# A change to a kernel

A Trainium2 kernel in Tile for eight cores. Each change is traced through the code before it is run; then its result is given, and at the end why.

## The inputs

From the reference program:

~~~python
kernel_name = 'mk_xattn_ffn_d1_seqx_r2_3bedf5'
~~~

The reference program's inputs, by name, type and shape, before any split over the cores:

~~~text
x: bfloat16 [4, 2048, 512]
ctx_1024: bfloat16 [4, 154, 512]
L0_xattn_Wq: bfloat16 [512, 1024]
L0_xattn_Wkv: bfloat16 [512, 2048]
L0_xattn_Wout: bfloat16 [1024, 512]
L0_xattn_bout: bfloat16 [512]
L0_ffn_w1: bfloat16 [2048, 512]
L0_ffn_b1: bfloat16 [2048]
L0_ffn_w2: bfloat16 [512, 2048]
L0_ffn_b2: bfloat16 [512]
L0_ffn_gamma: bfloat16 [512]
L0_ffn_beta: bfloat16 [512]
~~~

## The kernel

This version passes the check below.

~~~python
import contextlib
import concourse.bass as bass
from concourse import mybir
from concourse.libnrt import PhysicalAddress, get_dma_mask_from_physical, logical_to_physical_core_id
from concourse.masks import make_identity
F32 = mybir.dt.float32
BF = mybir.dt.bfloat16
FP16 = mybir.dt.float16
I16 = mybir.dt.int16
ALU = mybir.AluOpType
ACT = mybir.ActivationFunctionType
AX = mybir.AxisListType
D, HID, CTX, INNER = 512, 2048, 154, 1024
HALF = CTX // 2
EPS = 1e-5
GROUP = 256
KD = D // 128
KH = HID // 128
KI = INNER // 128
RANKS = [list(range(8))]
def phys_of(arm, logical):
    return logical_to_physical_core_id(logical, arm.node_id_4, trn_type="TRN2")
def input_shard_spec():
    b = ("core_a", "core_b")
    c = ("core_a", "core_b", "hbm")
    return {
        "x": (b, "hbm", None),
        "ctx_1024": (b, None, None),
        "L0_ffn_w1": (c, None),
        "L0_ffn_w2": (None, c),
    }
def kernel(tc, ins, outs):
    nc = tc.nc
    x, ctx = ins["x"], ins["ctx_1024"]
    wkv, wout, bout = ins["L0_xattn_Wkv"], ins["L0_xattn_Wout"], ins["L0_xattn_bout"]
    w1, b1, w2, b2 = ins["L0_ffn_w1"], ins["L0_ffn_b1"], ins["L0_ffn_w2"], ins["L0_ffn_b2"]
    gamma, beta = ins["L0_ffn_gamma"], ins["L0_ffn_beta"]
    out = outs[0][:, :, :].rearrange("b (h s) n -> (b h) s n", h=2)
    with contextlib.ExitStack() as es:
        P = lambda name, bufs=1, **k: es.enter_context(tc.tile_pool(name=name, bufs=bufs, **k))
        const = P("const")
        work = P("work", 2)
        grp = P("grp", 2)
        ps = P("ps", 1, space=bass.MemoryType.PSUM)
        pro_stack = contextlib.ExitStack()
        pro = pro_stack.enter_context(tc.tile_pool(name="pro", bufs=1))
        es.enter_context(tc.manual_schedule(engines={mybir.EngineType.Pool, mybir.EngineType.DVE, mybir.EngineType.PE}))
        w1s = pro.tile([128, 2, D], BF, name="w1s")
        nc.sync.dma_start(out=w1s[:], in_=w1[:, :].rearrange("(s p) n -> p s n", p=128))
        w2s = pro.tile([128, KD, 256], BF, name="w2s")
        ca = pro.tile([128, 2, D], BF, name="ca")
        nc.sync.dma_start(out=ca[0:HALF, :, :], in_=ctx[0, :, :].rearrange("(t p) n -> p t n", t=2))
        rows = const.tile([1, 4, D], BF, name="rows")
        b1r = const.tile([KH, 128], BF, name="b1r")
        for i, v in enumerate((bout, gamma, beta, b2)):
            nc.sync.dma_start(out=rows[:, i, :], in_=v[None, :])
        nc.sync.dma_start(out=b1r[:], in_=b1[:].rearrange("(t p) -> t p", p=128))
        wv = [pro.tile([128, KD, 512], BF, name=f"wv{i}") for i in range(2)]
        wo = [pro.tile([128, 4, D], BF, name=f"wo{i}") for i in range(2)]
        for i in range(2):
            nc.sync.dma_start(out=wv[i][:], in_=wkv[:, INNER + 512 * i : INNER + 512 * (i + 1)].rearrange("(k p) n -> p k n", p=128))
        order = (1, 2, 3, 0)
        xs = {g: const.tile([128, 2, D], BF, name=f"xs{g}") for g in order}
        def load_x(g, eng):
            return eng.dma_start(out=xs[g][:], in_=x[0, g * 256 : (g + 1) * 256, :].rearrange("(t p) n -> p t n", t=2))
        ident = const.tile([128, 128], BF, name="ident")
        make_identity(nc, ident[:])
        ones = const.tile([128, 128], F32, name="ones")
        nc.vector.memset(ones[:], 1.0)
        ones_bf = const.tile([128, 128], BF, name="ones_bf")
        nc.vector.memset(ones_bf[:], 1.0)
        nhalf = const.tile([128, 2], F32, name="nhalf")
        nc.vector.memset(nhalf[:], -0.5)
        warm = const.tile([128, 2], F32, name="warm")
        nc.scalar.activation(out=warm[:], in_=nhalf[:], func=ACT.Gelu)
        tab = const.tile([128, 3], F32, name="tab")
        nc.vector.memset(tab[:, 0:1], 1.0)
        nc.vector.memset(tab[:, 1:2], 0.0)
        nc.vector.memset(tab[:, 2:3], 1.0)
        flags = pro.tile([128, 2], F32, name="flags")
        half = nc.gpsimd.partition_id() % 2
        nc.gpsimd.tensor_copy(out=flags[:], in_=tab[:, bass.ds(half, 2)])
        stat = const.tile([128, 2, 8], F32, name="stat")
        w1q = const.tile([128, 2, 8, D], BF, name="w1q")
        w2q = const.tile([128, 2, 8, D], BF, name="w2q")
        part = const.tile([128, 2], F32, name="part")
        junk = pro.tile([128, 2, D], BF, name="junk")
        mcol = const.tile([128, 2], F32, name="mcol")
        sw = const.tile([128, 2], F32, name="sw")
        w1o = pro.tile([128, 2, KD, 128], BF, name="w1o")
        w2o = pro.tile([128, 2, KD, 128], BF, name="w2o")
        gb = const.tile([128, D], FP16, name="gb")
        bb = const.tile([128, D], FP16, name="bb")
        b2b = const.tile([128, D], BF, name="b2b")
        b1c = const.tile([128, KH], F32, name="b1c")
        tot = const.tile([128, 2], F32, name="tot")
        wp = [None, None]
        w2c = w2s[:].rearrange("p k (s n) -> p s k n", s=2)
        wn = (w1s[:].rearrange("p s (k n) -> p s k n", k=KD), w2c)
        wo_, wq_ = (w1o, w2o), (w1q, w2q)
        def reach(i):
            nc.scalar.activation(out=junk[:], in_=(w1s, w2s)[i][:].rearrange("p a b -> p (a b)").rearrange("p (a b) -> p a b", a=2), func=ACT.Abs, accum_out=part[:, i : i + 1])
            inc = cc.remote_dma_broadcast_einops(stat[:, i], part[:, i : i + 1], remote_sem=cc.sems[3 * i], repeat="R p f -> S p (R f)")
            cc.wait_inc(cc.sems[3 * i], inc, acquire=[stat[:, i]])
        def turn(i):
            wp[i] = ps.tile([128, 2, KD, 128], BF, name="wp", tag="z", bufs=3)
            for s in range(2):
                for k in range(KD):
                    nc.tensor.transpose(wp[i][:, s, k, :], wn[i][:, s, k, :], ident[:])
        def total(i):
            mp = ps.tile([128, 8], F32, name="mp", tag="mi", bufs=1)
            nc.tensor.matmul(mp[:], ones[:], stat[:, i], start=True, stop=True)
            nc.vector.tensor_reduce(out=tot[:, i : i + 1], in_=mp[:], axis=AX.X, op=ALU.add)
            nc.vector.tensor_scalar(out=mcol[:, i : i + 1], in0=tot[:, i : i + 1], scalar1=1.0 / (D * HID), scalar2=EPS, op0=ALU.mult, op1=ALU.max)
            nc.vector.reciprocal(out=sw[:, i : i + 1], in_=mcol[:, i : i + 1])
        def ternary(i):
            waits = []
            wi = [work.tile([128, KD, 128], I16, name="wi") for _ in range(2)]
            for s in range(2):
                nc.vector.tensor_scalar(out=wi[s][:], in0=wp[i][:, s], scalar1=sw[:, i : i + 1], scalar2=-1.0, op0=ALU.mult, op1=ALU.max)
            for s in range(2):
                nc.vector.tensor_scalar(out=wo_[i][:, s], in0=wi[s][:], scalar1=1.0, scalar2=None, op0=ALU.min)
                inc = cc.remote_dma_broadcast_einops(wq_[i][:, s], wo_[i][:, s].rearrange("p a b -> p (a b)"), remote_sem=cc.sems[1 + 3 * i + s], repeat="R p f -> S p R f")
                waits.append((1 + 3 * i + s, inc, wq_[i][:, s]))
            for k, inc, dst in waits:
                cc.wait_inc(cc.sems[k], inc, acquire=[dst])
        weights = contextlib.ExitStack()
        cc = weights.enter_context(tc.collective(replica_groups=RANKS, shared_outs=[stat[:], w1q[:], w2q[:]], sems=6))
        reach(0)
        turn(0)
        mt = ps.tile([128, KD], F32, name="mt", tag="o", bufs=2)
        for k in range(KD):
            for t in range(2):
                nc.tensor.matmul(mt[:, k : k + 1], ca[0:HALF, t, k * 128 : (k + 1) * 128], ones_bf[0:HALF, 0:1], start=t == 0, stop=t == 1)
        ct = pro.tile([128, KD, CTX + 1], BF, name="ct")
        nc.vector.tensor_scalar(out=ct[:, :, CTX], in0=mt[:], scalar1=1.0 / CTX, scalar2=None, op0=ALU.mult)
        cp = [ps.tile([128, KD, 80], BF, name=f"cp{t}", tag="tr", bufs=2) for t in range(2)]
        for t in range(2):
            for k in range(KD):
                nc.tensor.transpose(cp[t][:, k, 0:HALF], ca[0:HALF, t, k * 128 : (k + 1) * 128], ident[:HALF, :HALF])
        m0 = pro.tile([128, KD], F32, name="m0")
        nc.vector.tensor_scalar(out=m0[:], in0=ct[:, :, CTX], scalar1=flags[:, 1:2], scalar2=None, op0=ALU.mult)
        for t in range(2):
            nc.vector.scalar_tensor_tensor(
                out=ct[:, :, t * HALF : (t + 1) * HALF], in0=cp[t][:, :, 0:HALF], scalar=flags[:, 0:1],
                in1=m0[:].unsqueeze(2).to_broadcast([128, KD, HALF]), op0=ALU.mult, op1=ALU.add)
        for i, dst in ((1, gb), (2, bb), (3, b2b)):
            pt = ps.tile([128, D], F32, name="pt", tag="o", bufs=2)
            nc.tensor.matmul(pt[:], ones_bf[0:1, :], rows[:, i, :], start=True, stop=True)
            cpy = nc.scalar.copy(out=dst[:], in_=pt[:])
            if i == 1:
                with tc.issue_after(cpy.ins):
                    for i in range(2):
                        nc.scalar.dma_start(out=wo[i][:], in_=wout[512 * i : 512 * (i + 1), :].rearrange("(k p) n -> p k n", p=128))
                    load_x(order[0], nc.scalar)
                    nc.scalar.dma_start(out=w2s[:], in_=w2[:, :].rearrange("(o p) n -> p o n", p=128))
                    load_x(order[1], nc.scalar)
        b1p = ps.tile([128, KH], BF, name="b1p", tag="mi", bufs=1)
        nc.tensor.transpose(b1p[:], b1r[:], ident[:KH, :KH])
        nc.scalar.copy(out=b1c[:], in_=b1p[:])
        vt = pro.tile([128, KI, 256], BF, name="vt")
        def values(q):
            vp = ps.tile([128, 2, CTX + 1], F32, name="vp", tag="tr", bufs=2)
            for j in range(2):
                n = q * 2 + j
                for k in range(KD):
                    nc.tensor.matmul(vp[:, j, :], wv[n // 4][:, k, (n % 4) * 128 : (n % 4 + 1) * 128], ct[:, k, :], start=k == 0, stop=k == KD - 1)
            nc.scalar.copy(out=vt[:, q * 2 : q * 2 + 2, 0 : CTX + 1], in_=vp[:])
        values(0)
        values(1)
        total(0)
        values(2)
        values(3)
        ternary(0)
        for g in order[2:]:
            load_x(g, nc.gpsimd)
        nc.vector.tensor_copy(out=vt[:, :, CTX + 1 : 256], in_=vt[:, :, CTX : CTX + 1].to_broadcast([128, KI, 255 - CTX]))
        up = ps.tile([128, D], F32, name="up", tag="o", bufs=2)
        nc.tensor.matmul(up[:], ones_bf[0:1, :], rows[:, 0, :], start=True, stop=False)
        for n in range(KI):
            nc.tensor.matmul(up[:], vt[:, n, CTX : CTX + 1].to_broadcast([128, 128]), wo[n // 4][:, n % 4, :], start=False, stop=n == KI - 1)
        ub = const.tile([128, D], F32, name="ub")
        ub2 = const.tile([128, D], F32, name="ub2")
        us = const.tile([128, 2, D], F32, name="us")
        def special(t):
            uq = ps.tile([128, D], F32, name="uq", tag=("tr", "z")[t], bufs=(2, 3)[t])
            nc.tensor.matmul(uq[:], ones_bf[0:1, :], rows[:, 0, :], start=True, stop=False)
            for n in range(KI):
                nc.tensor.matmul(uq[:], vt[:, n, t * 128 : (t + 1) * 128], wo[n // 4][:, n % 4, :], start=False, stop=n == KI - 1)
            return uq
        hq, xb = {}, {}
        def residual(g):
            if g == order[0]:
                nc.gpsimd.tensor_tensor(out=ub2[:], in0=ub[:], in1=b2b[:], op=ALU.add)
            if g == 0:
                for t in range(2):
                    nc.gpsimd.tensor_tensor(out=us[:, t, :], in0=us[:, t, :], in1=b2b[:], op=ALU.add)
            xb[g] = grp.tile([128, 2, D], F32, name="xb", bufs=2)
            for t in range(2):
                nc.gpsimd.tensor_tensor(out=xb[g][:, t, :], in0=xs[g][:, t, :], in1=us[:, t, :] if g == 0 else ub2[:], op=ALU.add)
        def norm(g):
            T = range(2)
            first = g == order[0]
            x1 = work.tile([128, 2, D], F32, name="x1")
            def x1_(t):
                u = us[:, t, :] if g == 0 else up[:] if first else ub[:]
                (nc.vector if first else nc.gpsimd).tensor_tensor(out=x1[:, t, :], in0=xs[g][:, t, :], in1=u, op=ALU.add)
            st = work.tile([128, 2, 6], F32, name="st")
            mv = work.tile([128, 2, 2], F32, name="mv")
            vv = work.tile([128, 2], F32, name="vv")
            r = work.tile([128, 2], F32, name="r")
            nmr = work.tile([128, 2], F32, name="nmr")
            xh = work.tile([128, 2, D], FP16, name="xh")
            y = work.tile([128, 2, D], FP16, name="y")
            h = work.tile([128, 2, D], FP16, name="h")
            mx = work.tile([128, 2], F32, name="mx")
            inv = work.tile([128, 2], F32, name="inv")
            s = work.tile([128, 2], F32, name="s")
            qi = work.tile([128, 2, D], I16, name="qi")
            hd = work.tile([128, 2, D], BF, name="hd")
            cols = [slice(t, t + 1) for t in T]
            def bn_(c):
                for t in c:
                    nc.vector.bn_stats(out=st[:, t, :], in_=x1[:, t, :])
                for t in c:
                    nc.vector.bn_aggr(out=mv[:, t, :], in_=st[:, t, :])
                c = slice(c[0], c[-1] + 1)
                nc.vector.tensor_scalar(out=vv[:, c], in0=mv[:, c, 1], scalar1=1.0 + EPS, scalar2=EPS * EPS, op0=ALU.mult, op1=ALU.add)
                nc.gpsimd.tensor_tensor(out=r[:, c], in0=vv[:, c], in1=nhalf[:, c], op=ALU.pow)
            def xh_(c):
                d = slice(c[0], c[-1] + 1)
                nc.vector.scalar_tensor_tensor(out=nmr[:, d], in0=mv[:, d, 0], scalar=-1.0, in1=r[:, d], op0=ALU.mult, op1=ALU.mult)
                for t in c:
                    nc.scalar.activation(out=xh[:, t, :], in_=x1[:, t, :], func=ACT.Identity, bias=nmr[:, cols[t]], scale=r[:, cols[t]])
            if first:
                x1_(0)
                bn_([0])
                x1_(1)
                bn_([1])
                yield
                yield
                xh_([0])
                xh_([1])
            else:
                for t in T:
                    x1_(t)
                yield
                bn_([0, 1])
                yield
                xh_([0, 1])
            yield
            def y_(t):
                nc.vector.tensor_tensor(out=y[:, t, :], in0=xh[:, t, :], in1=gb[:], op=ALU.mult)
            def h_(t):
                nc.vector.tensor_tensor(out=h[:, t, :], in0=y[:, t, :], in1=bb[:], op=ALU.add)
            def mx_(t):
                nc.vector.tensor_reduce(out=mx[:, cols[t]], in_=h[:, t, :], axis=AX.X, op=ALU.max, apply_absolute_value=True)
            def inv_(t):
                nc.vector.tensor_scalar(out=inv[:, cols[t]], in0=mx[:, cols[t]], scalar1=EPS, scalar2=1.0 / 127.0, op0=ALU.max, op1=ALU.mult)
            def s_(t):
                nc.vector.reciprocal(out=s[:, cols[t]], in_=inv[:, cols[t]])
            def qi_(t):
                nc.vector.tensor_scalar(out=qi[:, t, :], in0=h[:, t, :], scalar1=s[:, cols[t]], scalar2=127.0, op0=ALU.mult, op1=ALU.min)
            def hd_(t):
                nc.vector.tensor_scalar(out=hd[:, t, :], in0=qi[:, t, :], scalar1=inv[:, cols[t]], scalar2=None, op0=ALU.mult)
            for f, t in ((y_, 0), (h_, 0), (mx_, 0), (y_, 1), (inv_, 0), (h_, 1), (s_, 0), (mx_, 1), (qi_, 0), (inv_, 1), (hd_, 0), (s_, 1), (qi_, 1), (hd_, 1)):
                f(t)
            yield hd
        def to_channels(g, hd):
            hq[g] = grp.tile([128, KD, GROUP], BF, name="hq", bufs=2)
            for t in range(2):
                tp = ps.tile([128, KD, 128], BF, name="tp", tag="tr", bufs=2)
                for k in range(KD):
                    nc.tensor.transpose(tp[:, k, :], hd[:, t, k * 128 : (k + 1) * 128], ident[:])
                nc.scalar.copy(out=hq[g][:, :, t * 128 : (t + 1) * 128], in_=tp[:])
        def layer1(g, hooks):
            G = grp.tile([128, KH, GROUP], BF, name="G")
            for i in range(KH):
                z = ps.tile([128, D], F32, name="z", tag="z", bufs=3)[:, 0:GROUP]
                s, r = i // 8, i % 8
                j = 2 * r + s
                for k in range(KD):
                    nc.tensor.matmul(z, w1q[:, s, r, k * 128 : (k + 1) * 128], hq[g][:, k, :], start=k == 0, stop=k == KD - 1)
                nc.scalar.activation(out=G[:, i, :], in_=z, func=ACT.Gelu, bias=b1c[:, j : j + 1], scale=mcol[:, 0:1])
                hooks.get(i, lambda: None)()
            return G
        class Quant:
            def __init__(self, G):
                self.G = G
                self.acc = work.tile([128, 4, GROUP], BF, name="acc")
            def partial(self, c):
                ab = self.acc if c == 0 else work.tile([128, 4, GROUP], BF, name="ab")
                nc.vector.tensor_scalar(out=ab[:].bitcast(I16), in0=self.G[:, c * 4 : c * 4 + 4, :].bitcast(I16), scalar1=0x7FFF, scalar2=None, op0=ALU.bitwise_and)
                if c:
                    nc.vector.tensor_tensor(out=self.acc[:], in0=self.acc[:], in1=ab[:], op=ALU.max)
            def fold(self):
                acc = self.acc
                nc.vector.tensor_tensor(out=acc[:, 0:2, :], in0=acc[:, 0:2, :], in1=acc[:, 2:4, :], op=ALU.max)
                nc.vector.tensor_tensor(out=acc[:, 0, :], in0=acc[:, 0, :], in1=acc[:, 1, :], op=ALU.max)
            def rowmax(self):
                ap_ = ps.tile([128, 2, 128], BF, name="ap_", tag="mi", bufs=1)
                for i in range(2):
                    nc.tensor.transpose(ap_[:, i, :], self.acc[:, 0, i * 128 : (i + 1) * 128], ident[:])
                m2 = work.tile([128, 2], F32, name="m2")
                nc.vector.tensor_reduce(out=m2[:], in_=ap_[:], axis=AX.X, op=ALU.max)
                iv = work.tile([128, 2], F32, name="iv")
                nc.vector.tensor_scalar(out=iv[:], in0=m2[:], scalar1=EPS, scalar2=1.0 / 127.0, op0=ALU.max, op1=ALU.mult)
                self.s2 = work.tile([128, 2], BF, name="s2")
                with nc.allow_low_precision("quant scale, used consistently"):
                    nc.vector.reciprocal(out=self.s2[:], in_=iv[:])
            def scale(self):
                sp = ps.tile([128, 2, 128], F32, name="sp", tag="mi", bufs=1)
                for i in range(2):
                    nc.tensor.matmul(sp[:, i, :], self.s2[:, i : i + 1].to_broadcast([128, 128]), ident[:], start=True, stop=True)
                is2 = work.tile([128, 2], F32, name="is2")
                nc.vector.reciprocal(out=is2[:], in_=self.s2[:])
                self.c2 = work.tile([128, 2], F32, name="c2", bufs=4)
                nc.vector.tensor_scalar(out=self.c2[:], in0=is2[:], scalar1=mcol[:, 1:2], scalar2=None, op0=ALU.mult)
                sb = work.tile([128, GROUP], BF, name="sb")
                nc.vector.tensor_copy(out=sb[:], in_=sp[:].rearrange("p a b -> p (a b)"))
                self.Q = grp.tile([128, KH, GROUP], BF, name="Q")
                for c in range(4):
                    G4 = self.G[:, c * 4 : c * 4 + 4, :]
                    qi = G4.bitcast(I16)
                    nc.vector.tensor_tensor(out=qi, in0=G4, in1=sb[:].unsqueeze(1).to_broadcast([128, 4, GROUP]), op=ALU.mult)
                    if c < 2:
                        nc.vector.tensor_copy(out=self.Q[:, c * 4 : c * 4 + 4, :], in_=qi)
                    else:
                        nc.scalar.copy(out=self.Q[:, c * 4 : c * 4 + 4, :], in_=qi)
        w2f = w2q[:].rearrange("p s r n -> p (s r) n")
        def layer2(g, q, t, hooks={}, c0=0, c1=D):
            o = ps.tile([128, D], F32, name="o", tag="o", bufs=2)
            for j in range(KH):
                nc.tensor.matmul(o[:, c0:c1], q.Q[:, j, t * 128 : (t + 1) * 128], w2f[:, j, c0:c1], start=j == 0, stop=j == KH - 1)
                hooks.get(j, lambda: None)()
            nc.vector.scalar_tensor_tensor(out=ev[:, g, 0, t, c0:c1], in0=o[:, c0:c1], scalar=q.c2[:, t : t + 1], in1=xb[g][:, t, c0:c1], op0=ALU.mult, op1=ALU.add)
        def send(piece, g, t0, t1, c0=0, c1=D):
            flat = lambda a: a.rearrange("p t n -> p (t n)") if t1 - t0 > 1 else a[:, 0]
            recv = cc.sems[piece]
            for arm in tc.SwitchCoreId([mybir.EngineType.Pool, mybir.EngineType.SP], n=256):
                rank = arm.logical % 8
                base = arm.logical - rank
                root = phys_of(arm, base)
                if rank == 0:
                    if piece == 0:
                        cc.wait_entry_barrier(synchronizes=[])
                    total = 0
                    for r in range(1, 8):
                        total += get_dma_mask_from_physical(phys_of(arm, base + r), root).bit_count()
                    cc.wait_inc(recv, total, acquire=[ev[:, g, :, t0:t1, c0:c1]])
                    for t in range(t0, t1):
                        r0 = g * 256 + t * 128
                        nc.sync.dma_start(out=out[:, r0 : r0 + 128, c0:c1].rearrange("r p n -> p r n"), in_=ev[:, g, :, t, c0:c1])
                else:
                    pa = PhysicalAddress.from_phys(root)
                    cc.remote_dma(
                        flat(ev[:, g, rank, t0:t1, c0:c1]), flat(ev[:, g, 0, t0:t1, c0:c1]),
                        remote_sem=recv, pid=pa.pnc, routing_id=pa.rid,
                        dma_engine_mask=get_dma_mask_from_physical(phys_of(arm, base + rank), root))
        def parts(q, *cs):
            for c in cs:
                q.partial(c)
        g0, g1, g2, g3 = order
        n0, n1, n2, n3 = (norm(g) for g in order)
        next(n0)
        nc.scalar.copy(out=ub[:], in_=up[:])
        uq = [special(t) for t in range(2)]
        next(n1)
        next(n0)
        next(n0)
        reach(1)
        hd0 = next(n0)
        for t in range(2):
            nc.scalar.copy(out=us[:, t, :], in_=uq[t][:])
        turn(1)
        to_channels(g0, hd0)
        total(1)
        next(n1)
        next(n1)
        ternary(1)
        weights.close()
        pro_stack.close()
        evp = P("evp")
        ev = evp.tile([128, 4, 8, 2, D], BF, name="ev")
        cc = es.enter_context(tc.collective(replica_groups=RANKS, shared_outs=[ev[:]], sems=6))
        box = {}
        G = layer1(g0, {5: lambda: box.update(h=next(n1)), 12: lambda: to_channels(g1, box["h"])})
        next(n2)
        residual(g0)
        q0 = Quant(G)
        parts(q0, 0, 1, 2, 3)
        q0.fold()
        next(n2)
        G = layer1(g1, {3: q0.rowmax, 6: q0.scale})
        next(n2)
        next(n3)
        residual(g1)
        hd2 = next(n2)
        q1 = Quant(G)
        parts(q1, 0, 1, 2, 3)
        q1.fold()
        layer2(g0, q0, 0)
        layer2(g0, q0, 1, {3: lambda: to_channels(g2, hd2), 11: q1.rowmax})
        send(0, g0, 0, 2)
        next(n3)
        G = layer1(g2, {2: q1.scale})
        next(n3)
        residual(g2)
        hd3 = next(n3)
        q2 = Quant(G)
        parts(q2, 0, 1, 2, 3)
        q2.fold()
        layer2(g1, q1, 0)
        layer2(g1, q1, 1, {3: lambda: to_channels(g3, hd3), 11: q2.rowmax})
        send(1, g1, 0, 2)
        G = layer1(g3, {2: q2.scale})
        residual(g3)
        q3 = Quant(G)
        parts(q3, 0, 1, 2, 3)
        q3.fold()
        layer2(g2, q2, 0, {12: q3.rowmax})
        layer2(g2, q2, 1, {3: q3.scale})
        send(2, g2, 0, 2)
        layer2(g3, q3, 0)
        send(3, g3, 0, 1)
        for k in range(2):
            layer2(g3, q3, 1, {}, k * 256, k * 256 + 256)
            send(4 + k, g3, 1, 2, k * 256, k * 256 + 256)
~~~

## The check

Each version is built for the chip and then run in the instruction-level simulator with its race detector on. The run must end, and the outputs must be finite and agree with the reference within bounds. A version can fail by a data race, a semaphore race, a deadlock, NaN or inf, wrong values, a read of memory that it has not written, or a refusal by the build. The simulator fills memory that was never written with NaN and refuses most reads of bytes that still belong to an earlier tile. Tile gives a tile its slot at its first write; tiles of one tag take their slots in the order in which the code first writes them, while other ready work may be reordered; a deadlock over slots is found when the kernel is built.

## Change 1, to the kernel above

~~~diff
--- before.py
+++ after.py
@@ -44,7 +44,7 @@
         ps = P("ps", 1, space=bass.MemoryType.PSUM)
         pro_stack = contextlib.ExitStack()
         pro = pro_stack.enter_context(tc.tile_pool(name="pro", bufs=1))
-        es.enter_context(tc.manual_schedule(engines={mybir.EngineType.Pool, mybir.EngineType.DVE, mybir.EngineType.PE}))
+        es.enter_context(tc.manual_schedule(engines={mybir.EngineType.Pool, mybir.EngineType.DVE, mybir.EngineType.PE, mybir.EngineType.Activation}))
         w1s = pro.tile([128, 2, D], BF, name="w1s")
         nc.sync.dma_start(out=w1s[:], in_=w1[:, :].rearrange("(s p) n -> p s n", p=128))
         w2s = pro.tile([128, KD, 256], BF, name="w2s")
@@ -195,10 +195,10 @@
             if g == 0:
                 for t in range(2):
                     nc.gpsimd.tensor_tensor(out=us[:, t, :], in0=us[:, t, :], in1=b2b[:], op=ALU.add)
-            xb[g] = grp.tile([128, 2, D], F32, name="xb", bufs=2)
+            xb[g] = grp.tile([128, 2, D], F32, name="xb", bufs=3)
             for t in range(2):
                 nc.gpsimd.tensor_tensor(out=xb[g][:, t, :], in0=xs[g][:, t, :], in1=us[:, t, :] if g == 0 else ub2[:], op=ALU.add)
-        def norm(g):
+        def norm(g, hd_act=False):
             T = range(2)
             first = g == order[0]
             x1 = work.tile([128, 2, D], F32, name="x1")
@@ -262,7 +262,10 @@
             def qi_(t):
                 nc.vector.tensor_scalar(out=qi[:, t, :], in0=h[:, t, :], scalar1=s[:, cols[t]], scalar2=127.0, op0=ALU.mult, op1=ALU.min)
             def hd_(t):
-                nc.vector.tensor_scalar(out=hd[:, t, :], in0=qi[:, t, :], scalar1=inv[:, cols[t]], scalar2=None, op0=ALU.mult)
+                if hd_act:
+                    nc.scalar.activation(out=hd[:, t, :], in_=qi[:, t, :], func=ACT.Copy, scale=inv[:, cols[t]])
+                else:
+                    nc.vector.tensor_scalar(out=hd[:, t, :], in0=qi[:, t, :], scalar1=inv[:, cols[t]], scalar2=None, op0=ALU.mult)
             for f, t in ((y_, 0), (h_, 0), (mx_, 0), (y_, 1), (inv_, 0), (h_, 1), (s_, 0), (mx_, 1), (qi_, 0), (inv_, 1), (hd_, 0), (s_, 1), (qi_, 1), (hd_, 1)):
                 f(t)
             yield hd
@@ -288,13 +291,21 @@
             def __init__(self, G):
                 self.G = G
                 self.acc = work.tile([128, 4, GROUP], BF, name="acc")
-            def partial(self, c):
-                ab = self.acc if c == 0 else work.tile([128, 4, GROUP], BF, name="ab")
-                nc.vector.tensor_scalar(out=ab[:].bitcast(I16), in0=self.G[:, c * 4 : c * 4 + 4, :].bitcast(I16), scalar1=0x7FFF, scalar2=None, op0=ALU.bitwise_and)
-                if c:
-                    nc.vector.tensor_tensor(out=self.acc[:], in0=self.acc[:], in1=ab[:], op=ALU.max)
-            def fold(self):
+            def absolute(self, dst, c):
+                nc.vector.tensor_scalar(out=dst[:].bitcast(I16), in0=self.G[:, c * 4 : c * 4 + 4, :].bitcast(I16), scalar1=0x7FFF, scalar2=None, op0=ALU.bitwise_and)
+            def partial(self, *cs):
+                for c in cs:
+                    ab = self.acc if c == 0 else work.tile([128, 4, GROUP], BF, name="ab")
+                    self.absolute(ab, c)
+                    if c:
+                        nc.vector.tensor_tensor(out=self.acc[:], in0=self.acc[:], in1=ab[:], op=ALU.max)
+            def pair(self):
+                self.pm = work.tile([128, 4, GROUP], BF, name="pm")
+                nc.gpsimd.tensor_tensor(out=self.pm[:], in0=self.G[:, 8:12, :], in1=self.G[:, 12:16, :], op=ALU.abs_max)
+            def fold(self, pm=False):
                 acc = self.acc
+                if pm:
+                    nc.vector.tensor_tensor(out=acc[:], in0=acc[:], in1=self.pm[:], op=ALU.max)
                 nc.vector.tensor_tensor(out=acc[:, 0:2, :], in0=acc[:, 0:2, :], in1=acc[:, 2:4, :], op=ALU.max)
                 nc.vector.tensor_tensor(out=acc[:, 0, :], in0=acc[:, 0, :], in1=acc[:, 1, :], op=ALU.max)
             def rowmax(self):
@@ -325,8 +336,9 @@
                     nc.vector.tensor_tensor(out=qi, in0=G4, in1=sb[:].unsqueeze(1).to_broadcast([128, 4, GROUP]), op=ALU.mult)
                     if c < 2:
                         nc.vector.tensor_copy(out=self.Q[:, c * 4 : c * 4 + 4, :], in_=qi)
-                    else:
-                        nc.scalar.copy(out=self.Q[:, c * 4 : c * 4 + 4, :], in_=qi)
+            def finish(self):
+                for c in range(2, 4):
+                    nc.scalar.copy(out=self.Q[:, c * 4 : c * 4 + 4, :], in_=self.G[:, c * 4 : c * 4 + 4, :].bitcast(I16))
         w2f = w2q[:].rearrange("p s r n -> p (s r) n")
         def layer2(g, q, t, hooks={}, c0=0, c1=D):
             o = ps.tile([128, D], F32, name="o", tag="o", bufs=2)
@@ -357,69 +369,71 @@
                         flat(ev[:, g, rank, t0:t1, c0:c1]), flat(ev[:, g, 0, t0:t1, c0:c1]),
                         remote_sem=recv, pid=pa.pnc, routing_id=pa.rid,
                         dma_engine_mask=get_dma_mask_from_physical(phys_of(arm, base + rank), root))
-        def parts(q, *cs):
-            for c in cs:
-                q.partial(c)
         g0, g1, g2, g3 = order
-        n0, n1, n2, n3 = (norm(g) for g in order)
+        n0, n1, n2, n3 = (norm(g, i > 1) for i, g in enumerate(order))
         next(n0)
         nc.scalar.copy(out=ub[:], in_=up[:])
         uq = [special(t) for t in range(2)]
         next(n1)
+        reach(1)
         next(n0)
         next(n0)
-        reach(1)
         hd0 = next(n0)
+        turn(1)
         for t in range(2):
             nc.scalar.copy(out=us[:, t, :], in_=uq[t][:])
-        turn(1)
         to_channels(g0, hd0)
+        next(n1)
         total(1)
-        next(n1)
-        next(n1)
         ternary(1)
         weights.close()
+        next(n2)
+        residual(g0)
+        box = {}
+        def run(*fs):
+            return lambda: [f() for f in fs]
+        G = layer1(g0, {2: lambda: next(n1), 6: lambda: box.update(h=next(n1)), 13: lambda: to_channels(g1, box["h"])})
+        q0 = Quant(G)
+        q0.partial(0, 1, 2, 3)
+        q0.fold()
         pro_stack.close()
         evp = P("evp")
         ev = evp.tile([128, 4, 8, 2, D], BF, name="ev")
-        cc = es.enter_context(tc.collective(replica_groups=RANKS, shared_outs=[ev[:]], sems=6))
-        box = {}
-        G = layer1(g0, {5: lambda: box.update(h=next(n1)), 12: lambda: to_channels(g1, box["h"])})
-        next(n2)
-        residual(g0)
-        q0 = Quant(G)
-        parts(q0, 0, 1, 2, 3)
-        q0.fold()
-        next(n2)
-        G = layer1(g1, {3: q0.rowmax, 6: q0.scale})
+        G = layer1(g1, {5: q0.rowmax, 8: run(q0.scale, lambda: next(n2))})
+        q0.finish()
         next(n2)
         next(n3)
         residual(g1)
         hd2 = next(n2)
         q1 = Quant(G)
-        parts(q1, 0, 1, 2, 3)
-        q1.fold()
+        q1.pair()
+        q1.partial(0, 1)
+        cc = es.enter_context(tc.collective(replica_groups=RANKS, shared_outs=[ev[:]], sems=6))
         layer2(g0, q0, 0)
-        layer2(g0, q0, 1, {3: lambda: to_channels(g2, hd2), 11: q1.rowmax})
+        q1.fold(True)
+        layer2(g0, q0, 1, {3: lambda: to_channels(g2, hd2)})
         send(0, g0, 0, 2)
-        next(n3)
-        G = layer1(g2, {2: q1.scale})
+        G = layer1(g2, {5: q1.rowmax, 8: run(q1.scale, lambda: next(n3))})
+        q1.finish()
         next(n3)
         residual(g2)
         hd3 = next(n3)
         q2 = Quant(G)
-        parts(q2, 0, 1, 2, 3)
-        q2.fold()
+        q2.pair()
+        q2.partial(0, 1)
         layer2(g1, q1, 0)
-        layer2(g1, q1, 1, {3: lambda: to_channels(g3, hd3), 11: q2.rowmax})
+        q2.fold(True)
+        layer2(g1, q1, 1, {3: lambda: to_channels(g3, hd3)})
+        residual(g3)
         send(1, g1, 0, 2)
-        G = layer1(g3, {2: q2.scale})
-        residual(g3)
+        G = layer1(g3, {5: q2.rowmax, 8: q2.scale})
+        q2.finish()
         q3 = Quant(G)
-        parts(q3, 0, 1, 2, 3)
+        q3.partial(0, 1, 2, 3)
         q3.fold()
         layer2(g2, q2, 0, {12: q3.rowmax})
         layer2(g2, q2, 1, {3: q3.scale})
+        q3.finish()
         send(2, g2, 0, 2)
         layer2(g3, q3, 0)
         send(3, g3, 0, 1)
~~~

### Trace

1. The hunks, in order.
 - `manual_schedule` gains Activation, so ACT also issues in written order.
 - `xb` goes from `bufs=2` to `bufs=3` (pool grp).
 - `norm` gains `hd_act`, which puts `hd_` on ACT for n2 and n3.
 - `partial` takes several chunks. `pair` adds tile `pm` (pool work, default 2 slots) and a Pool `abs_max`. `fold(True)` merges `pm`.
 - `scale` loses its ACT copies, and `finish` does them later.
 - The main sequence moves, among others, `reach(1)`, `turn(1)`, the `us` copies, the `next` calls, `pro_stack.close()`, `evp`, the second collective, `rowmax`, `scale`, `residual(g0)` and `residual(g3)`.

2. Generator counts. n0 has four yields: bare, bare, after xh, hd. The calls are `next(n0)` before `ub`, two after `reach(1)`, then `hd0`, so four. n1: one before `reach(1)`, one before `total(1)`, hook 2 (xh), hook 6 (hd), so four. n2: before `residual(g0)`, hook 8 of `layer1(g1)`, after `q0.finish()`, `hd2`. n3: before `residual(g1)`, hook 8 of `layer1(g2)`, after `q1.finish()`, `hd3`. All counts match, and hook 13 reads `box["h"]` after hook 6 sets it.

3. PSUM slots. The sizes fill all eight banks: z 3, o 2, tr 2, mi 1. Tag z is first written by wp[0], uq[1], wp[1], which take three different slots, so `turn(1)` ahead of the `us` copies does not wait for them. Tag tr runs vp(3), uq[0], tp0, tp1. tp0 takes vp(3)'s slot and tp1 needs uq[0]'s, which is freed by `nc.scalar.copy(out=us[:, t, :], in_=uq[t][:])`. Those copies precede the tp copies on ACT, so there is no cycle.

4. Does in-order ACT close a cycle? At `reach(1)`, ACT waits for w2s, whose load was issued on the ACT queue after the gb copy, well earlier. Hook 2 of `layer1(g0)` puts n1's xh on ACT. It needs `r` from Pool, issued before `next(n2)` and `residual(g0)`, and `nmr` from DVE; neither needs a later Gelu. In `layer1(g1)`, hook 5 transposes `acc`, ready from `q0.fold()`, and hook 8 only uses PE, DVE and Pool. `hd2` on ACT follows all of `layer1(g1)`, and its inputs come from DVE. The transposes reading it are at hook 3 of `layer2(g0, q0, 1)`. Each edge points backward in written order.

5. Late `finish`. `scale` writes int16 over G in chunks 2 and 3, and `finish` reads `self.G[...].bitcast(I16)`. Could another `layer1` take that slot first? G has two slots; q0's G is reused by `layer1(g2)`, and `q0.finish()` comes right after `layer1(g1)`. q1 and q2 follow the same spacing. For q3, `scale` is at hook 3 of `layer2(g2, q2, 1)` and `q3.finish()` precedes `layer2(g3, q3, 0)`. Every Q chunk is written before layer 2 reads it.

6. `pair` reads `G[:, 8:16]` on Pool before `scale` overwrites G. DVE's in-place write therefore carries a tracked dependency on Pool, and `fold(True)` reads `pm` after it is written. Both inputs are SBUF, so the Trainium skill's bar on GpSimd in PSUM is not touched. It does not say whether `abs_max` is taken there. `ACT.Copy` with a per-partition scale has SBUF operands; ACT takes such pointers.

7. Space. Two additions grow long-lived pools: a third xb slot, 2*512*4 = 4096 B, and two pm slots, 2*(4*256*2) = 4096 B. Is there room beside ev? The pools live with evp are const, work and grp. Bytes per partition follow.
 - const: rows 4096 (a one-partition tile still reserves its bytes on all 128), b1r 256, four xs 8192, ident 256, ones 512, ones_bf 256, w1q and w2q 32768, gb, bb and b2b 3072, ub and ub2 4096, us 4096. Sum 57600, before the small tiles.
 - work at two slots: wi 2048, x1 8192, xh, y, h, qi and hd 5*4096 = 20480, acc 4096, ab 4096, pm 4096, sb 1024. Sum 44032.
 - grp: xb 3*4096 = 12288, hq 4096, G 16384, Q 16384. Sum 49152.
 - evp: 4*8*2*512*2 = 65536.

8. The total is 57600 + 44032 + 49152 + 65536 = 216320 B. The small statistics tiles (nhalf, tab, stat, mcol, b1c, st, mv, vv, r, c2 and others) can only add to it, roughly 1 KiB with padding. The Trainium skill's SBUF page gives 224 KiB active per partition on trn2 and a 16 KiB descriptor scratch, leaving about 208 KiB, or about 212,800 B. The excess is at least about 3500 B.

9. Does anything shrink to make room? The pro pool (w1s, w2s, ca, wv, wo, vt and so on, about 34 KB) is closed before `evp = P("evp")`, and it is not in the sum. Its space is what ev partly takes over. No tile of const, work or grp is removed: `ab` still serves `partial`, and `xb` and `pm` only add. The old sum is 216320 - 8192 = 208128 B plus the small tiles, about 209.3 KB, which is under about 212,800. So the kernel above fits with some 3.5 KB spare, and 8192 B more does not.

10. Could pools opened before evp be given back? `const`, `work` and `grp` are entered on `es`, which closes only at the end. us, xs, w1q and w2q are all still read later. The four pools coexist.

11. Remaining places. xb with three slots: `residual(g3)` takes g0's slot and follows `layer2(g0, ...)`. The second collective is entered after ev exists and before the first ev write in `layer2(g0, q0, 0)`. The sends keep pieces 0 to 5, so the semaphore counts do not change.

12. Weighing. Ordering, slots and generator counts close on their lines. The allocation exceeds the usable partition by over 3 KB and is met at build time on every schedule, before anything runs. The remaining doubt is whether the full 16 KiB scratch is held back in this build, and the printed lines do not alter it. The forecast is that the build refuses the kernel for lack of SBUF when `evp` is placed.

Verdict before the run: the build refuses it (chance of passing: 29 in 100).

### Result

The version was refused by the build.

~~~text
AssertionError: tensor_tensor on nc.gpsimd: abs_max with in0 dt.bfloat16, in1 dt.bfloat16 and out dt.bfloat16 has no Pool-engine datapath: with a floating-point out the Pool engine runs only pow, or add, subtract and mult on floating-point inputs (neuron-cc: NCC_IBIR766 "the Pool engine only supports pow/add/subtract/mult for float TensorTensor", or NCC_IXCG966 / NCC_IXCG083 when in0 is a 32- or 64-bit integer); use nc.vector.tensor_tensor
~~~

## Trying a fix

The message refuses `abs_max` with bfloat16 inputs and output on `nc.gpsimd`: in `tensor_tensor` with floating-point inputs and output Pool runs only pow, add, subtract and mult. The change's new `pair` is that call: `G` and `pm` are BF. Trace step 6 left the opcode open. The other Pool calls use add or pow. A repair needs the same maximum of magnitudes on an engine that has it; the message names `nc.vector.tensor_tensor`, and DVE does the neighbouring `partial`.

Space is a second slip by steps 7 to 9: 216320 B plus small tiles against about 212,800 B. `pm` in one slot saves 2048 B, since `q1.fold(True)` precedes `q2.pair()`. `rows` and `b1r` are last read before `pro_stack.close()`; in `pro` they save 4352 B beside `ev`. The third `xb` slot stays.

~~~diff
--- before.py
+++ after.py
@@ -51,6 +51,6 @@
         ca = pro.tile([128, 2, D], BF, name="ca")
         nc.sync.dma_start(out=ca[0:HALF, :, :], in_=ctx[0, :, :].rearrange("(t p) n -> p t n", t=2))
-        rows = const.tile([1, 4, D], BF, name="rows")
-        b1r = const.tile([KH, 128], BF, name="b1r")
+        rows = pro.tile([1, 4, D], BF, name="rows")
+        b1r = pro.tile([KH, 128], BF, name="b1r")
         for i, v in enumerate((bout, gamma, beta, b2)):
             nc.sync.dma_start(out=rows[:, i, :], in_=v[None, :])
@@ -301,6 +301,6 @@
                         nc.vector.tensor_tensor(out=self.acc[:], in0=self.acc[:], in1=ab[:], op=ALU.max)
             def pair(self):
-                self.pm = work.tile([128, 4, GROUP], BF, name="pm")
-                nc.gpsimd.tensor_tensor(out=self.pm[:], in0=self.G[:, 8:12, :], in1=self.G[:, 12:16, :], op=ALU.abs_max)
+                self.pm = work.tile([128, 4, GROUP], BF, name="pm", bufs=1)
+                nc.vector.tensor_tensor(out=self.pm[:], in0=self.G[:, 8:12, :], in1=self.G[:, 12:16, :], op=ALU.abs_max)
             def fold(self, pm=False):
                 acc = self.acc
~~~

The refused Pool call is gone, and `pair`, `fold` and `scale` follow each other on DVE, so one `pm` slot closes no cycle. The listed tiles now total 209920 B, about 211.3 KB with the small ones, under about 212,800 B. What remains open is whether DVE takes `abs_max` as a maximum of both magnitudes, the `ACT.Copy` form with a pointer scale, and a fault behind the first, such as ordering under in-order ACT. A pass is more likely than not. Chance of passing: 73 in 100.

The patched version stopped with an error in the simulator.

~~~text
concourse.bass_interp.WorkerFailure: Worker process crashed during simulation: 1 (exit code 1), 2 (exit code 1), 3 (exit code 1), 4 (exit code 1), 5 (exit code 1), 6 (exit code 1), 7 (exit code 1), 8 (exit code 1)
Worker 1 raised NotImplementedError: DVE TensorTensor out=[dt.bfloat16@pm_756_set:[[1024, 128], [1, 1024]]] in=[dt.bfloat16@G_589_set+2048:[[4096, 128], [1, 1024]], dt.bfloat16@G_589_set+3072:[[4096, 128], [1, 1024]]] op=AluOpType.abs_max  layer=timed_kernel: abs_max has no VectorE implementation on trn2 (neuron-cc rejects it); use GpSimd
(The other workers' errors are in this exception's `raised`, and on stderr.)
~~~

### A second try, on top of the first

The run shows that the first cause was right and its patch fell short: the Pool refusal is gone and the build completes, so space did not stop it, but the opcode kept for DVE has no implementation there. The message names `TensorTensor` with `pm`, `G` at offsets 2048 and 3072, which are 8 and 12 times `GROUP` = 256, and `abs_max`. It advises GpSimd, yet the first message refused that engine for bfloat16.

The repair has to build the maximum from operations already passing in this kernel: `absolute` clears the sign bit with 0x7FFF, and `ALU.max` joins two BF tiles on DVE. `pair` therefore takes chunk 2 into `pm`, chunk 3 into an `ab` tile, and joins them. No other line uses `abs_max`; `mx_` uses a reduce with max, as the passing kernel did.

~~~diff
--- before.py
+++ after.py
@@ -302,5 +302,8 @@
             def pair(self):
                 self.pm = work.tile([128, 4, GROUP], BF, name="pm", bufs=1)
-                nc.vector.tensor_tensor(out=self.pm[:], in0=self.G[:, 8:12, :], in1=self.G[:, 12:16, :], op=ALU.abs_max)
+                ab = work.tile([128, 4, GROUP], BF, name="ab")
+                self.absolute(self.pm, 2)
+                self.absolute(ab, 3)
+                nc.vector.tensor_tensor(out=self.pm[:], in0=self.pm[:], in1=ab[:], op=ALU.max)
             def fold(self, pm=False):
                 acc = self.acc
~~~

Both operations are those of `partial`, so values and opcodes hold. The `ab` tile in `pair` is last read by the maximum right behind it on DVE, before `partial(0, 1)` writes the next one, so two slots suffice and no bytes are added. The build has already accepted the layout. An open risk lies past the earlier stop: the ordering around the second collective. A pass is likely. Chance of passing: 85 in 100.

The patched version passed the check.

The pass confirms that sign clearing and `ALU.max` on DVE give the values `pair` needs; the patched version was not run on a chip. The patch cures the fault for the check and gives up the move of this maximum to Pool. The first try's "The other Pool calls use add or pow" holds for `tensor_tensor` only: `flags` is filled by `nc.gpsimd.tensor_copy`. No run tested the space hunks alone, so they are unproven.

## Why change 1 failed

The rule is an operand rule of the build: an elementwise operation is legal only for an engine that takes it with these dtypes, and Pool's list for a floating-point output is short. Before the change the kernel stayed inside it, because its Pool `tensor_tensor` calls were additions and one power, and `partial` made the magnitudes on DVE from a bitwise mask and a maximum. The second run adds that DVE has no `abs_max` in this form either, so moving the line to DVE does not cure it.

On a chip. The build refuses this version, so no program exists and nothing reaches a chip.

The trace in hindsight. The build refusal was foreseen, but by a wrong cause: the trace blamed SBUF space. Step 6 touched the deciding line and left open whether `abs_max` is taken on Pool. Step 12's "The forecast is that the build refuses the kernel for lack of SBUF when `evp` is placed" is false: the refusal came at the Pool instruction. Its "The remaining doubt is whether the full 16 KiB scratch is held back in this build" is false too, since the question left open in step 6 was also a doubt, and the one that decided. Recounted, step 7's tile sizes hold and give step 8's 216320 B. No run confirms or refutes the space fault, because the first try mended both at once: one `pm` slot and `rows` and `b1r` in `pro` leave 209920 B plus small tiles in the patched version.

To carry over. When a change moves an elementwise operation to another engine, check the operation together with its input and output dtypes against what that engine accepts, before adding up space. With a floating-point output, `abs_max` in `tensor_tensor` is refused on Pool by the build, and by the simulator's message it has no implementation on DVE on trn2; for bfloat16, build it on DVE from a sign mask and a maximum.
